# A change to a kernel

A Trainium2 kernel in Tile. Each change is traced through the code before it is run; then its result is given, and at the end why.

## The inputs

The reference program's inputs, by name, type and shape:

~~~text
x: float32 [2708, 128]
adj: float32 [2708, 2708]
L0_gnn_W: float32 [128, 128]
L0_gnn_b: float32 [128]
L1_gnn_Wq: float32 [1024, 128]
L1_gnn_Wk: float32 [1024, 128]
L1_gnn_Wv: float32 [1024, 128]
L1_gnn_Wo: float32 [128, 1024]
L2_gnn_W_n: float32 [128, 128]
L2_gnn_b_n: float32 [128]
L2_gnn_W_c: float32 [128, 128]
L2_gnn_b_c: float32 [128]
L2_gnn_gamma: float32 [128]
L2_gnn_beta: float32 [128]
L3_gnn_weight: float32 [128, 128]
L3_gnn_bias: float32 [128]
L3_gnn_w1: float32 [128, 256]
L3_gnn_b1: float32 [128]
~~~

## The kernel

This version passes the check below. Parts that the changes do not touch are left out, as marked.

~~~python
from contextlib import ExitStack
from itertools import chain
import concourse.bass as bass
import concourse.tile as tile
from concourse import mybir
from concourse.masks import make_identity
from concourse._compat import with_exitstack
FP = mybir.dt.float32
AF = mybir.ActivationFunctionType
ALU = mybir.AluOpType
AX = mybir.AxisListType
PSUM = bass.MemoryType.PSUM
DRAM = bass.MemoryType.DRAM
P = 128
BF = mybir.dt.bfloat16
BK = 512
HEAD = 8
GRP = 4
SLOT = 32
KS = 16
SEG = 5
CAND = 8 * SEG
ROOM = (16, 9, 8, 7, 7, 7, 6, 6, 6, 5, 5, 5, 5, 4, 4, 4, 4, 3, 3, 3, 2, 2)
STAY = 8
I32 = mybir.dt.int32
# ... lines 26 to 56 left out
):
    nc = tc.nc
    N, C = x.shape
    assert C == P
    HD = wq.shape[0]
    assert HD == C * HEAD
    KC = HD // P
    NG = C // GRP
    rows = _cuts(N, P)
    NT = len(rows)
    NF = N // P
    REM = N - NF * P
    cols = _cuts(N, BK)
    NC = len(cols)
# ... lines 71 to 73 left out
    const = ctx.enter_context(tc.tile_pool(name="const", bufs=1))
    keep = ctx.enter_context(tc.tile_pool(name="keep", bufs=1))
    dram = ctx.enter_context(tc.tile_pool(name="dram", bufs=1, space=DRAM))
    ident = const.tile([P, P], FP, name="ident")
    make_identity(nc, ident)
    ones = const.tile([P, P], FP, name="ones")
    nc.gpsimd.memset(ones, 1.0)
    eps = const.tile([P, 1], FP, name="eps")
    nc.gpsimd.memset(eps, EPS)
    x_sb = keep.tile([P, NT, C], FP, name="x_sb")
    deg = keep.tile([P, NT], FP, name="deg")
# ... lines 85 to 90 left out
    for t, (r0, _) in enumerate(rows):
# ... lines 92 to 100 left out
    ovf = keep.tile([1, 1], I32, name="ovf")
# ... lines 102 to 108 left out
    def neighbours(t, sz, a, pool, seg0, at48):
        cv = pool.tile([P, 2, CAND], FP, name="n_cv")
        ci = pool.tile([P, CAND], I32, name="n_ci")
        for i, (c0, w) in enumerate(segs):
            nc.vector.max(cv[:sz, 0, 8 * i : 8 * i + 8], a[:sz, c0 : c0 + w])
        yield
        for i, (c0, w) in enumerate(segs):
# ... lines 116 to 119 left out
        for i in range(0, KS, 8):
            v = nval[:sz, t, i : i + 8]
            src = cv[:sz, i // 8]
# ... lines 123 to 155 left out
    def load_rows(eng, dst, src):
        if NF:
            eng.dma_start(dst[:, :NF], src[: NF * P].rearrange("(t p) c -> p t c", p=P))
        if REM:
            eng.dma_start(dst[:REM, NF], src[NF * P :])
    def store_rows(eng, dst, src):
        if NF:
            eng.dma_start(dst[: NF * P].rearrange("(t p) c -> p t c", p=P), src[:, :NF])
        if REM:
            eng.dma_start(dst[NF * P :], src[:REM, NF])
    load_rows(nc.sync, x_sb, x)
    def row_of(pool, src, name):
        r = pool.tile([1, src.shape[0]], FP, name=name)
        nc.sync.dma_start(r, src.rearrange("(o c) -> o c", o=1))
        return r
# ... lines 171 to 174 left out
    def transposed(pool, work, ps, src, name):
        r, c = src.shape
        nr, ncc = r // P, c // P
        nat = work.tile([P, nr, c], FP, name=f"{name}_nat", tag="w_nat")
        nc.sync.dma_start(nat, src.rearrange("(t p) c -> p t c", p=P))
        dst = pool.tile([P, ncc, r], FP, name=name)
        for j in range(ncc):
            for i0, iw in _cuts(nr, 4):
                pt = ps.tile([P, BK], FP, name="w_ps", tag="tr")
                for i in range(iw):
                    nc.tensor.transpose(
                        pt[:, i * P : (i + 1) * P], nat[:, i0 + i, j * P : (j + 1) * P], ident
                    )
                nc.vector.tensor_copy(dst[:, j, i0 * P : (i0 + iw) * P], pt[:, : iw * P])
        return dst
    def norm_relu(pool, ps, name):
        h = pool.tile([P, NT, C], FP, name=f"h_{name}")
        hT = pool.tile([C, N], FP, name=f"hT_{name}")
        mv = pool.tile([P, NT, 2], FP, name=f"mv_{name}")
        nc.gpsimd.memset(mv, 1.0)
        for t, (_, sz) in enumerate(rows):
            st = pool.tile([P, nc.vector.BN_STATS_DIM], FP, name="ln_st", tag="ln_st", bufs=3)
            nc.vector.bn_stats(st[:sz], x_sb[:sz, t])
            nc.vector.bn_aggr(mv[:sz, t], st[:sz])
        rstd = pool.tile([P, NT], FP, name=f"rstd_{name}")
        nc.scalar.activation(rstd, mv[:, :, 1], AF.Sqrt, bias=eps)
        nc.vector.reciprocal(rstd, rstd)
        for t, (_, sz) in enumerate(rows):
            nc.vector.tensor_scalar(
                h[:sz, t], x_sb[:sz, t], mv[:sz, t, 0:1], rstd[:sz, t : t + 1],
                ALU.subtract, ALU.mult,
            )
            nc.scalar.activation(h[:sz, t], h[:sz, t], AF.Relu)
        for t0, tw in _cuts(NT, 4):
            pt = ps.tile([P, BK], FP, name="ln_ps", tag="tr")
            s0 = rows[t0][0]
            w = rows[t0 + tw - 1][0] + rows[t0 + tw - 1][1] - s0
            for t in range(tw):
                sz = rows[t0 + t][1]
                nc.tensor.transpose(
                    pt[:, t * P : t * P + sz], h[:sz, t0 + t], ident[:sz, :sz]
                )
            nc.vector.tensor_copy(hT[:, s0 : s0 + w], pt[:, :w])
        return h, hT
    pre = ExitStack()
    bp = pre.enter_context(tc.tile_pool(name="l01", bufs=1))
    hT = bp.tile([C, N], FP, name="hT")
    with ExitStack() as ph:
        lp = ph.enter_context(tc.tile_pool(name="l0", bufs=1))
# ... lines 224 to 226 left out
        tp = ph.enter_context(tc.tile_pool(name="l0_adjT", bufs=STAY))
        ps = ph.enter_context(tc.tile_pool(name="l0_ps", bufs=3, space=PSUM))
        pm = ph.enter_context(tc.tile_pool(name="l0_pm", bufs=2, space=PSUM))
        pa = ph.enter_context(tc.tile_pool(name="l0_pa", bufs=1, space=PSUM))
        def weight_turned(src, name):
            nat = ap.tile([P, KC, C], FP, name=f"{name}_nat", tag="a_nat")
            nc.sync.dma_start(nat, src.rearrange("(t p) c -> p t c", p=P))
            dst = bp.tile([P, HD], FP, name=name)
# ... lines 235 to 243 left out
        def rows_of_adj(t):
            r0, sz = rows[t]
# ... lines 246 to 248 left out
        def turned(t, a, both):
            sz = rows[t][1]
            at = tp.tile([P, NT, P], FP, name="a_tr")
            for m0, mw in _cuts(NT, 4):
                pt = ps.tile([P, 4, P], FP, name="a_ps", tag="tr")
                whole = sum(rows[m0 + m][1] == P for m in range(mw))
                for m in range(mw):
                    c0, cw = rows[m0 + m]
# ... lines 257 to 268 left out
        mv = lp.tile([P, NT, 2], FP, name="mv_0")
        nc.gpsimd.memset(mv, 1.0)
        with tc.manual_schedule():
# ... lines 272 to 280 left out
            rstd = lp.tile([P, NT], FP, name="rstd_0")
# ... lines 282 to 284 left out
                pt = ps.tile([P, BK], FP, name="ln_ps", tag="tr")
# ... lines 286 to 334 left out
            for i, t in enumerate(order):
                r0, sz = rows[t]
# ... lines 337 to 348 left out
                if t in early:
                    found.append(neighbours(t, sz, a, np_, seg0, at48))
# ... lines 351 to 354 left out
                seen.append(t)
# ... lines 356 to 360 left out
            for t in stay:
                nc.vector.scalar_tensor_tensor(
                    x_sb[:, t], sums0[t // 4][:, t % 4], dinv[:, t : t + 1], x_sb[:, t],
                    ALU.mult, ALU.add,
# ... lines 365 to 367 left out
            def normed_rows(t0, tw):
                hg = hp.tile([P, 4, C], FP, name="h_1", bufs=2)
                for t in range(t0, t0 + tw):
                    sz = rows[t][1]
                    st = hp.tile([P, nc.vector.BN_STATS_DIM], FP, name="ln_st")
                    nc.vector.bn_stats(st[:sz], x_sb[:sz, t])
                    nc.vector.bn_aggr(mv[:sz, t], st[:sz])
                yield
                r = rs1[:, t0 : t0 + tw]
                nc.scalar.activation(r, mv[:, t0 : t0 + tw, 1], AF.Sqrt, bias=eps)
                yield
                nc.vector.reciprocal(r, r)
                for t in range(t0, t0 + tw):
                    sz = rows[t][1]
                    nc.vector.tensor_scalar(
                        hg[:sz, t - t0], x_sb[:sz, t], mv[:sz, t, 0:1], rs1[:sz, t : t + 1],
                        ALU.subtract, ALU.mult,
                    )
                for t in range(t0, t0 + tw):
                    sz = rows[t][1]
                    nc.scalar.activation(hg[:sz, t - t0], hg[:sz, t - t0], AF.Relu)
                yield
                pt = ps.tile([P, BK], FP, name="ln_ps", tag="tr")
                s0 = rows[t0][0]
                w = rows[t0 + tw - 1][0] + rows[t0 + tw - 1][1] - s0
                for t in range(t0, t0 + tw):
                    sz = rows[t][1]
                    o = (t - t0) * P
                    nc.tensor.transpose(pt[:, o : o + sz], hg[:sz, t - t0], ident[:sz, :sz])
                nc.scalar.copy(hT[:, s0 : s0 + w], pt[:, :w])
                yield
            def norm(n):
                for _ in range(n):
                    while normed and next(normed[0], "done") == "done":
                        normed.pop(0)
            groups = _cuts(NT, 4)
            while groups and sum(groups[0]) <= STAY:
                normed.append(normed_rows(*groups.pop(0)))
            def product(t):
                sz = rows[t][1]
                at = there.pop(t)
                po = pm.tile([P, C], FP, name="l0_o", tag="mm")
                for m, (_, mz) in enumerate(rows):
# ... lines 411 to 414 left out
            def added(t, po):
                sz = rows[t][1]
                nc.vector.scalar_tensor_tensor(
                    x_sb[:sz, t], po[:sz], dinv[:sz, t : t + 1], x_sb[:sz, t],
                    ALU.mult, ALU.add,
                )
                if groups and sum(groups[0]) == t + 1:
                    normed.append(normed_rows(*groups.pop(0)))
            def positive(t):
                at = there.pop(t)
                for i, a in enumerate((at[:, :NF], at[:REM, NF:])):
                    n = a.shape[0]
                    nc.scalar.activation(
                        junk[:n, : a.shape[1] * P].rearrange("p (t c) -> p t c", c=P),
                        a, AF.Relu, scale=-1.0, accum_out=below[:n, 2 * t + i : 2 * t + i + 1],
# ... lines 430 to 432 left out
            for t in range(STAY, NT):
                if t + 3 < NT:
                    nat.append(rows_of_adj(t + 3))
                a = nat[t - STAY]
                sz = rows[t][1]
                if t not in early:
                    found.append(neighbours(t, sz, a, np_, seg0, at48))
                    look(2)
                there[t] = turned(t, a, False)
                if t - STAY + 1 < STAY:
                    positive(t - STAY + 1)
                nc.scalar.activation(
                    junk[:sz], a[:sz], AF.Relu, scale=-1.0,
                    accum_out=below[:sz, 2 * t : 2 * t + 1],
                )
                if t > STAY:
                    pos[t - 1] = product(t - 1)
                if t - 2 in pos:
                    added(t - 2, pos.pop(t - 2))
                look(3)
                norm(2)
            pos[NT - 1] = product(NT - 1)
            added(NT - 2, pos.pop(NT - 2))
            while found:
                look(1)
# ... lines 458 to 463 stand in the diff
    qkv_d = dram.tile([N * (P - 1) + NT * P, QKV], FP, name="qkv_d")
    o_d = dram.tile([N * P, HEAD], FP, name="o_d")
    q_n = dram.tile([NT * P, C, HEAD], FP, name="q_n")
    kv_n = dram.tile([NT * P, C, 2 * HEAD], FP, name="kv_n")
    more_n = dram.tile([NT * P, C, VW], FP, name="more_n")
    o_g = dram.tile([NG, P, GRP * NT * VW], FP, name="o_g")
    WHOLE = N // NT
    LEFT = N - WHOLE * NT
    assert WHOLE < P and 0 < LEFT < NT
    def load_group(eng, dst, g):
        for i in range(GRP):
            r0 = (g * GRP + i) * N
            eng.dma_start(
                dst[:, i].rearrange("p t k -> p (t k)"),
                qkv_d[r0 : r0 + P * NT].rearrange("(p t) k -> p (t k)", t=NT),
            )
    def store_group(eng, g, src):
        flat = o_d[g * GRP * N : (g + 1) * GRP * N].rearrange("(i n) k -> i n k", n=N)
        even = WHOLE // 16 * 16
        for p0, p1, nt in ((0, even, NT), (even, WHOLE, NT), (WHOLE, WHOLE + 1, LEFT)):
            eng.dma_start(
                flat[:, p0 * NT : p0 * NT + (p1 - p0) * nt].rearrange(
                    "i (p t) k -> p i (t k)", t=nt
                ),
                src[p0:p1, :, :nt].rearrange("p i t k -> p i (t k)"),
            )
    def store_nodes(eng, dst, src):
        eng.dma_start(dst.rearrange("(p t) k -> p t k", t=NT), src)
    top = keep.tile([P, 4], FP, name="top")
    most2 = keep.tile([P, 2, C], FP, name="most2")
    x1_d = dram.tile([N, C], FP, name="x1_d")
    store_rows(nc.sync, x1_d, x_sb)
    def in_order(pool, ps):
        B = KS + 1
        cnt = pool.tile([P, NT], FP, name="s_cnt")
        on = pool.tile([P, NT, KS], FP, name="s_on")
        nc.vector.tensor_scalar(on, nval, 0.0, None, ALU.is_gt)
        nc.vector.reduce_sum(cnt, on, axis=AX.X)
        ki = pool.tile([P, B, NT], I32, name="s_ki")
        nc.gpsimd.iota(ki, pattern=[[-1, B], [0, NT]], base=KS, channel_multiplier=0)
        ui = pool.tile([P, P], I32, name="s_ui")
        nc.gpsimd.iota(ui, pattern=[[1, P]], base=0, channel_multiplier=-1)
# ... lines 506 to 508 left out
        nc.vector.tensor_scalar(up, up, 0.0, None, ALU.is_gt)
        is_in = pool.tile([P, B, NT], FP, name="s_in")
        nc.vector.tensor_copy(is_in, ki)
        nc.vector.tensor_tensor(
            is_in, is_in, cnt[:, None].to_broadcast([P, B, NT]), ALU.is_equal
# ... lines 514 to 517 left out
        pt = ps.tile([P, BK], FP, name="s_tot", tag="tr")
        nc.tensor.matmul(pt[:, :W], ones, flat_in, start=True, stop=True)
# ... lines 520 to 522 left out
        pt = ps.tile([P, BK], FP, name="s_pre", tag="tr")
# ... lines 524 to 529 left out
        while w < W:
            nc.vector.tensor_copy(b[:, :w], a[:, :w])
            nc.vector.tensor_tensor(b[:, w:], a[:, w:], a[:, : W - w], ALU.add)
# ... lines 533 to 535 left out
        nc.vector.tensor_tensor(a, a, pre, ALU.add)
        nc.vector.tensor_tensor(a, a, flat_in, ALU.mult)
        place = pool.tile([P, NT], FP, name="s_place")
        nc.vector.reduce_sum(
            place, a.rearrange("p (b t) -> p t b", t=NT), axis=AX.X
        )
        at = pool.tile([P, NT], I32, name="s_at")
        nc.vector.tensor_copy(at, place)
        yield
        for t, (_, sz) in enumerate(rows):
            nc.gpsimd.indirect_dma_start(
                out=list_d,
                out_offset=bass.IndirectOffsetOnAxis(ap=at[:sz, t : t + 1], axis=0),
                in_=rec[:sz, t],
                in_offset=None,
# ... lines 551 to 553 left out
    with ExitStack() as ph:
        lp = ph.enter_context(tc.tile_pool(name="l1p", bufs=1))
        so = ph.enter_context(tc.tile_pool(name="l1p_so", bufs=1))
        op = ph.enter_context(tc.tile_pool(name="l1o", bufs=1))
        ps = ph.enter_context(tc.tile_pool(name="l1p_ps", bufs=2, space=PSUM))
        pm = ph.enter_context(tc.tile_pool(name="l1p_pm", bufs=6, space=PSUM))
# ... lines 560 to 563 left out
        with tc.manual_schedule():
# ... lines 565 to 567 left out
            sort = in_order(so, ps)
            n = 0
            for t, (r0, sz) in enumerate(rows):
                ot = ots[t % 3]
                for i in range(3):
                    scale = (C**-0.5, 1.0, 1.0)[i]
# ... lines 574 to 612 left out
    def project_out(both, turn_bank, sum_bank, woT, t):
        r0, sz = rows[t]
# ... lines 615 to 619 left out
        pt = turn_bank()
# ... lines 621 to 642 left out
    with ExitStack() as ph:
        lp = ph.enter_context(tc.tile_pool(name="l1_c", bufs=1))
# ... lines 645 to 647 left out
        sm = ph.enter_context(tc.tile_pool(name="l1_sm", bufs=2))
# ... lines 649 to 656 left out
        cw = lp.tile([P, NT, KS], FP, name="c_w")
# ... lines 658 to 735 left out
        def prepare(g, got):
# ... lines 737 to 751 left out
            part = sm.tile([P, GRP, VW], FP, name="v_part")
# ... lines 753 to 808 left out
        def sorted_rows():
# ... lines 810 to 814 left out
            for t, room in enumerate(ROOM):
                c0 = min(room, KS - 1)
# ... lines 817 to 823 left out
        S = 1
        def from_neighbours():
# ... lines 826 to 829 left out
            todo = [(t, s0, w) for t in range(NT) for s0, w in _cuts(ROOM[t], S)]
            qs, kvs, cs, accs, dens = {}, {}, {}, {}, {}
            c_two = ps_c.tile([P, 2, S, C], FP, name="c_c")
            done = []
            def load(b):
                t, s0, w = todo[b]
                r0, sz = rows[t]
                if s0 == 0:
                    qs[t] = tm.tile([P, C, HEAD], FP, name="c_q", tag="c_q")
                    nc.gpsimd.indirect_dma_start(
                        out=qs[t][:sz].rearrange("p c k -> p (c k)"),
                        out_offset=None,
                        in_=q_n.rearrange("n c k -> n (c k)"),
                        in_offset=bass.IndirectOffsetOnAxis(ap=s_row[:sz, t], axis=0),
                    )
                kvs[b] = big.tile([P, S, C, 2, HEAD], FP, name="c_kv", tag="big")
                for e in range(w):
                    nc.gpsimd.indirect_dma_start(
                        out=kvs[b][:sz, e].rearrange("p c e k -> p (c e k)"),
                        out_offset=None,
                        in_=kv_n.rearrange("n c k -> n (c k)"),
                        in_offset=bass.IndirectOffsetOnAxis(
# ... lines 852 to 904 left out
            def store():
                while done:
# ... lines 907 to 914 left out
                    nc.gpsimd.indirect_dma_start(
                        out=more_n.rearrange("n c k -> n (c k)"),
                        out_offset=bass.IndirectOffsetOnAxis(ap=s_row[:sz, t], axis=0),
                        in_=acc[:sz].rearrange("p c k -> p (c k)"),
                        in_offset=None,
# ... lines 920 to 954 left out
        def normalise(g, ring):
            last = g == NG - 1
# ... lines 957 to 997 left out
        done = 0
        late = []
        for t, (r0, sz) in enumerate(rows):
# ... lines 1001 to 1024 left out
        def begin(summed):
# ... lines 1026 to 1028 left out
            last = norm and i == NG - 1
# ... lines 1030 to 1042 left out
        def step(n, summed):
# ... lines 1044 to 1048 left out
            wait = next(entry[0], None)
# ... lines 1050 to 1062 left out
        parts = [(0, mid), (mid, NT)]
# ... lines 1064 to 1094 left out
        def with_values(d, h):
            t0, t1 = parts[h]
# ... lines 1097 to 1135 left out
        def turn(d, c):
            h, t0, n = chunks[c]
# ... lines 1138 to 1142 left out
        def evaluate(d, c):
            h, t0, n = chunks[c]
# ... lines 1145 to 1164 left out
            nc.vector.reduce_sum(
                ros[g][:, t0 : t0 + n, i],
                z[:, :n],
                axis=AX.X,
            )
        def bounds():
# ... lines 1171 to 1180 left out
            nc.vector.tensor_reduce(top[:, 2:3], nval, axis=AX.XY, op=ALU.max)
            nc.vector.tensor_reduce(top[:, 3:4], nval, axis=AX.XY, op=ALU.min)
# ... lines 1183 to 1185 left out
            nc.vector.tensor_reduce(low, below, axis=AX.X, op=ALU.max)
            nc.vector.tensor_tensor(top[:, 3:4], top[:, 3:4], low, ALU.max)
            nc.vector.tensor_tensor(top[:, 3:4], top[:, 3:4], full, ALU.max)
            nc.vector.tensor_reduce(low, eighth, axis=AX.X, op=ALU.max)
            nc.vector.tensor_tensor(top[:, 3:4], top[:, 3:4], low, ALU.max)
            yield
            pt = ps_t.tile([P, BK], FP, name="g_tr", tag="tr")
            nc.tensor.transpose(pt[:4, :P], top, ident)
            t4 = sm.tile([4, 1], FP, name="top4")
            nc.vector.tensor_reduce(t4, pt[:4, :P], axis=AX.X, op=ALU.max)
            yield
            pt = ps_t.tile([P, BK], FP, name="g_tr", tag="tr")
            nc.tensor.transpose(pt[:1, :4], t4, ident[:4, :4])
# ... lines 1199 to 1204 left out
            nc.vector.tensor_scalar(bnd[:, 2:3], bnd[:, 2:3], float(MAX_ADJ), None, ALU.is_le)
            nc.vector.tensor_tensor(bnd[:, 4:5], bnd[:, 4:5], bnd[:, 2:3], ALU.mult)
            nc.vector.tensor_scalar(bnd[:, 1:2], bnd[:, 1:2], MOST**2, None, ALU.is_le)
            nc.vector.tensor_tensor(bnd[:, 4:5], bnd[:, 4:5], bnd[:, 1:2], ALU.mult)
            nc.vector.tensor_scalar(bnd[:, 5:6], bnd[:, 3:4], 0.0, None, ALU.is_le)
            nc.vector.tensor_scalar(ovf, bnd[:, 5:6], -1.0, 1.0, ALU.mult, ALU.add)
            yield
            pt = ps_t.tile([P, BK], FP, name="g_tr", tag="tr")
            nc.tensor.matmul(pt[:, :1], ones[0:1], bnd[:, 5:6], start=True, stop=True)
            nc.vector.tensor_copy(few, pt[:, :1])
            nc.vector.tensor_tensor(bnd[:, 4:5], bnd[:, 4:5], bnd[:, 5:6], ALU.mult)
            nc.vector.tensor_scalar(flag[:, 0:1], bnd[:, 4:5], -1.0, 1.0, ALU.mult, ALU.add)
            nc.vector.tensor_scalar(
                flag[:, 1:2], bnd[:, 4:5], -float(C), float(C), ALU.mult, ALU.add
            )
        limits = bounds()
        with tc.manual_schedule():
# ... lines 1222 to 1240 left out
            for d in range(D):
                asked = queries(d + 1) if d + 1 < D else iter(())
                for c in range(NCH):
                    if d + 2 < D and c == 0:
                        while len(got) <= (d + 2) // GRP:
                            run(soon.pop(0))
# ... lines 1247 to 1249 left out
                    if d + 2 < D:
                        for _ in range(5 if c < 2 else NCH * 3):
                            next(keyed, None)
# ... lines 1253 to 1255 left out
                    for _ in range(3 if c < 4 else NCH * 3):
                        next(asked, None)
# ... lines 1258 to 1264 left out
                        with_values(d + 2, int(c > 2))
                    if soon and next(soon[0], "done") == "done":
                        soon.pop(0)
                    n += 1
                    owed += PACE
                    while owed >= 1 and first is not None:
                        owed -= 1
                        if next(first, "done") == "done":
                            first = None
                    if first is None:
                        owed = 0
                        for _ in range(3):
                            step(n, max((d - 1) // GRP, 0))
                    if d >= D - 3:
                        next(limits, None)
                g = d // GRP
                if d % GRP == GRP - 1 and g < NG - 1:
                    sums(g, ros.pop(g))
                if (d + 2) % GRP == 0 and (d + 2) // GRP + 1 < NG:
                    soon.append(prepare((d + 2) // GRP + 1, got))
            for _ in limits:
                pass
            for e in under_way:
                e[1] = min(e[1], n)
# ... lines 1289 to 1294 stand in the diff
        ap = ph.enter_context(tc.tile_pool(name="l2_adj", bufs=4))
        natural = []
        def rows_of_adj2(t):
            r0, sz = rows[t]
            a = ap.tile([P, N], FP, name="a2")
            nc.sync.dma_start(a[:sz], adj[r0 : r0 + sz])
            natural.append(a)
# ... lines 1302 to 1323 stand in the diff
            gp = gh.enter_context(tc.tile_pool(name="l1g", bufs=1))
            gw = gh.enter_context(tc.tile_pool(name="l1g_w", bufs=2))
            g_l = gh.enter_context(tc.tile_pool(name="l1g_l", bufs=1, space=PSUM))
            g_t = gh.enter_context(tc.tile_pool(name="l1g_t", bufs=1, space=PSUM))
            g_o = gh.enter_context(tc.tile_pool(name="l1g_o", bufs=1, space=PSUM))
            once = nc.values_load(flag[:, 0:1], min_val=0, max_val=1)
            heads = nc.values_load(flag[:, 1:2], min_val=0, max_val=C)
            with tc.For_i(0, heads) as d:
                nat = []
                for at in (q_at, k_at, slice(2 * HEAD, QKV)):
                    a = gp.tile([P, NT, at.stop - at.start], FP, name=f"g_nat{len(nat)}")
                    load_rows(nc.sync, a, qkv_d[bass.ds(d * N, N), at])
                    nat.append(a)
                q, k, v = nat
                kT = gp.tile([HEAD, N], FP, name="g_kT")
                for t, (r0, sz) in enumerate(rows):
                    pt = g_t.tile([P, BK], FP, name="g_tr", tag="tr")
                    nc.tensor.transpose(pt[:HEAD, :sz], k[:sz, t], ident[:sz, :sz])
                    nc.vector.tensor_copy(kT[:, r0 : r0 + sz], pt[:HEAD, :sz])
                o = gp.tile([P, NT, HEAD], FP, name="g_o")
                for t, (r0, sz) in enumerate(rows):
                    an = gw.tile([P, N], FP, name="g_adj")
                    nc.sync.dma_start(an[:sz], adj[r0 : r0 + sz])
                    pt = g_t.tile([P, BK], FP, name="g_tr", tag="tr")
                    nc.tensor.transpose(pt[:HEAD, :sz], q[:sz, t], ident[:sz, :sz])
                    qT = gw.tile([HEAD, P], FP, name="g_qT")
                    nc.vector.tensor_copy(qT[:, :sz], pt[:HEAD, :sz])
                    pl = g_l.tile([P, NC, BK], FP, name="g_l")
                    for c, (c0, cw) in enumerate(cols):
                        nc.tensor.matmul(
                            pl[:sz, c, :cw], qT[:, :sz], kT[:, c0 : c0 + cw], start=True, stop=True
                        )
                        nc.vector.scalar_tensor_tensor(
                            an[:sz, c0 : c0 + cw],
                            pl[:sz, c, :cw],
                            0.5,
                            an[:sz, c0 : c0 + cw],
                            ALU.mult,
                            ALU.add,
                        )
                    mx = gw.tile([P, 1], FP, name="g_mx")
                    nc.vector.tensor_reduce(mx[:sz], an[:sz], axis=AX.X, op=ALU.max)
                    nc.vector.tensor_scalar_mul(mx[:sz], mx[:sz], -2.0)
                    nc.scalar.activation(an[:sz], an[:sz], AF.Exp, bias=mx[:sz], scale=2.0)
                    po = g_o.tile([P, VW], FP, name="g_acc")
                    for m, (m0, mz) in enumerate(rows):
                        pt = g_t.tile([P, BK], FP, name="g_tr", tag="tr")
                        nc.tensor.transpose(
                            pt[:mz, :sz], an[:sz, m0 : m0 + mz], ident[:sz, :sz]
# ... lines 1373 to 1379 left out
                    nc.vector.reciprocal(rs[:sz], po[:sz, HEAD:])
                    nc.vector.tensor_scalar_mul(o[:sz, t], po[:sz, :HEAD], rs[:sz])
                store_rows(nc.sync, o_d[bass.ds(d * N, N)], o)
            with tc.For_i(0, once):
                load_rows(nc.sync, x_sb, x1_d)
                woT = load_wo(gp, gp, g_t, "wo")
                for t in range(NT):
# ... lines 1387 to 1390 left out
                    for _ in project_out(
                        both,
                        lambda: g_l.tile([P, NC, BK], FP, name="g_l"),
# ... lines 1394 to 1398 left out
        ps = ph.enter_context(tc.tile_pool(name="l2_ps", bufs=2, space=PSUM))
        h, hT = norm_relu(lp, ps, "2")
        ag = lp.tile([C, N], FP, name="ag")
        with tc.tile_pool(name="l2_pa", bufs=1, space=PSUM) as pa:
            pg = pa.tile([C, NC, BK], FP, name="pg")
            for t, (r0, sz) in enumerate(rows):
                if t >= len(natural):
                    rows_of_adj2(t)
                a = natural[t]
                for c, (c0, cw) in enumerate(cols):
                    nc.tensor.matmul(
                        pg[:, c, :cw], h[:sz, t], a[:sz, c0 : c0 + cw],
                        start=t == 0, stop=t == NT - 1,
                    )
            for c, (c0, cw) in enumerate(cols):
                nc.vector.tensor_tensor(
                    ag[:, c0 : c0 + cw], pg[:, c, :cw], diB[:, c0 : c0 + cw], ALU.mult
                )
        y = lp.tile([C, N], FP, name="y2")
        st = lp.tile([C, NC, nc.vector.BN_STATS_DIM], FP, name="bn_st")
        for c, (c0, cw) in enumerate(cols):
            py = ps.tile([P, BK], FP, name="y_ps", tag="tr")
            nc.tensor.matmul(
                py[:, :cw], wnT[:, 0], ag[:, c0 : c0 + cw], start=True, stop=False
            )
            nc.tensor.matmul(
                py[:, :cw], wcT[:, 0], hT[:, c0 : c0 + cw], start=False, stop=True
            )
            nc.scalar.activation(y[:, c0 : c0 + cw], py[:, :cw], AF.Identity, bias=bias)
            nc.vector.bn_stats(st[:, c], y[:, c0 : c0 + cw])
        mv = lp.tile([C, 2], FP, name="bn_mv")
        nc.vector.bn_aggr(mv, st.rearrange("p c k -> p (c k)"))
# ... lines 1431 to 1481 stand in the diff
                nc.gpsimd.indirect_dma_start(
                    out=g[:sz, i],
                    out_offset=None,
                    in_=gate_d,
                    in_offset=bass.IndirectOffsetOnAxis(ap=idx[:sz, i : i + 1], axis=0),
                )
            z = pool.tile([P, KS, C], FP, name="z")[:, :k]
            nc.vector.tensor_tensor(
                z[:sz], g[:sz, :, :C], own[:sz, None].to_broadcast([sz, k, C]), ALU.add
            )
            nc.scalar.activation(z[:sz], z[:sz], AF.Sigmoid)
            c = pool.tile([P, KS], FP, name="c")[:, :k]
            nc.vector.reduce_sum(c[:sz], z[:sz], axis=AX.X)
            nc.vector.tensor_tensor(c[:sz], c[:sz], val[:sz], ALU.mult)
            nc.vector.tensor_tensor(
                z[:sz], g[:sz, :, C:], c[:sz, :, None].to_broadcast([sz, k, C]), ALU.mult
            )
            return z
        nc.vector.tensor_scalar_mul(s_val, s_val, few)
        with tc.tile_pool(name="l3_more", bufs=2) as mp, tc.tile_pool(
            name="l3_once", bufs=1
        ) as m1, tc.tile_pool(name="l3_mps", bufs=1, space=PSUM) as ps:
# ... lines 1504 to 1513 stand in the diff
                for t, (r0, sz) in enumerate(rows):
                    key = mp.tile([P, N], FP, name="key")
# ... lines 1516 to 1576 stand in the diff
                    mT = mp.tile([C, P], FP, name="more_T")
                    nc.vector.tensor_copy(mT[:, :sz], pt[:, :sz])
# ... lines 1579 to 1586 stand in the diff
            t, ot = ready.pop(0)
            sz = rows[t][1]
            nc.gpsimd.indirect_dma_start(
                out=out,
                out_offset=bass.IndirectOffsetOnAxis(ap=s_row[:sz, t], axis=0),
                in_=ot[:sz],
                in_offset=None,
            )
        sm = ph.enter_context(tc.tile_pool(name="l3_sm", bufs=2))
        ps = ph.enter_context(tc.tile_pool(name="l3_ps", bufs=3, space=PSUM))
        pm = ph.enter_context(tc.tile_pool(name="l3_pm", bufs=3, space=PSUM))
        for t, (_, sz) in enumerate(rows):
            row = bass.IndirectOffsetOnAxis(ap=s_row[:sz, t], axis=0)
            own = gp.tile([P, 2 * C], FP, name="own")
            nc.gpsimd.indirect_dma_start(
                out=own[:sz], out_offset=None, in_=own_d, in_offset=row
            )
            k = ROOM[t]
            z = gated(gp, own[:, :C], sz, s_nbr[:, t], s_val[:, t, :k], k)
            pu = ps.tile([C, P], FP, name="sup_ps")
            for i in range(k):
                nc.tensor.matmul(
                    pu[:, :sz], z[:sz, i], ident[:sz, :sz], start=i == 0, stop=i == k - 1
                )
            su = sm.tile([C, P], FP, name="sup")
            nc.scalar.copy(su[:, :sz], pu[:, :sz])
            po = pm.tile([P, C], FP, name="l3_o")
            nc.tensor.matmul(po[:sz], su[:, :sz], w3_sb, start=True, stop=False)
            nc.tensor.matmul(po[:sz], ones[0:1, :sz], b3_sb, start=False, stop=True)
            ot = gp.tile([P, C], FP, name="o3")
            nc.vector.tensor_tensor(ot[:sz], own[:sz, C:], po[:sz], ALU.add)
            ready.append((t, ot))
# ... lines 1619 to 1622 left out
_INS = [
    "x", "adj", "L0_gnn_W", "L0_gnn_b", "L1_gnn_Wq", "L1_gnn_Wk", "L1_gnn_Wv", "L1_gnn_Wo",
# ... lines 1625 to 1627 left out
def kernel(**inputs):
# ... lines 1629 to 1635 left out
    for name in _INS:
        a = _np.ascontiguousarray(inputs[name])
        arrays[f"in_{name}_dram"] = a
        args.append(
# ... lines 1640 to 1643 left out
    args.append(
# ... lines 1645 to 1650 left out
~~~

## The check

Each version is built for the chip and then run in the instruction-level simulator with its race detector on. The run must end, and the outputs must be finite and agree with the reference within bounds. A version can fail by a data race, a semaphore race, a deadlock, NaN or inf, wrong values, a read of memory that it has not written, or a refusal by the build. The simulator fills memory that was never written with NaN and refuses most reads of bytes that still belong to an earlier tile. Tile gives a tile its slot at its first write; tiles of one tag take their slots in the order in which the code first writes them, while other ready work may be reordered; a deadlock over slots is found when the kernel is built.

## Change 1, to the kernel above

~~~diff
--- before.py
+++ after.py
@@ -458,6 +458,12 @@
             added(NT - 1, pos.pop(NT - 1))
             while normed:
                 norm(1)
+    di_d = dram.tile([N, 1], FP, name="di_d")
+    di = keep.tile([P, NT, 1], FP, name="di")
+    nc.vector.tensor_scalar(di[:, :, 0], deg, 0.0, None, ALU.is_equal)
+    nc.vector.tensor_tensor(di[:, :, 0], di[:, :, 0], deg, ALU.add)
+    nc.vector.reciprocal(di[:, :, 0], di[:, :, 0])
+    store_rows(nc.sync, di_d, di)
     VW = HEAD + 1
     QKV = 3 * HEAD + 1
     q_at, k_at, v_at = (slice(i * HEAD, (i + 1) * HEAD) for i in range(3))
@@ -1289,6 +1295,12 @@
             while beside or under_way:
                 if not step(n, NG):
                     n += 1
+    gate_d = dram.tile([N + 1, 2 * C], FP, name="gate_d")
+    own_d = dram.tile([N, 2 * C], FP, name="own_d")
+    l3 = ctx.enter_context(tc.tile_pool(name="l3", bufs=1))
+    w3_sb = l3.tile([C, C], FP, name="w3_sb")
+    b3_sb = l3.tile([1, C], FP, name="b3_sb")
+    b1B = l3.tile([P, C], FP, name="b1B")
     with ExitStack() as ph:
         lp = ph.enter_context(tc.tile_pool(name="l2", bufs=1))
         wk_pool = ph.enter_context(tc.tile_pool(name="l2w", bufs=2))
@@ -1302,22 +1314,19 @@
         with tc.tile_pool(name="l2_ps0", bufs=2, space=PSUM) as ps:
             wnT = transposed(lp, wk_pool, ps, wn2, "wnT")
             wcT = transposed(lp, wk_pool, ps, wc2, "wcT")
+            w1T = transposed(l3, wk_pool, ps, w1, "w1T")
+            nc.sync.dma_start(w3_sb, w3)
+            nc.sync.dma_start(b3_sb, b3.rearrange("(o c) -> o c", o=1))
+            nc.sync.dma_start(b1B, b1.partition_broadcast(P))
             bias = column_of(lp, bn2, "bn2_sb")
             bc_sb = column_of(lp, bc2, "bc2_sb")
             g_sb = column_of(lp, gamma, "g_sb")
             be_sb = column_of(lp, beta, "be_sb")
             nc.vector.tensor_tensor(bias, bias, bc_sb, ALU.add)
-            di = lp.tile([P, NT], FP, name="di")
-            nc.vector.tensor_scalar(di, deg, 0.0, None, ALU.is_equal)
-            nc.vector.tensor_tensor(di, di, deg, ALU.add)
-            nc.vector.reciprocal(di, di)
             diB = lp.tile([P, N], FP, name="diB")
-            for t, (r0, sz) in enumerate(rows):
-                dg = lp.tile([P, P], FP, name="dg", tag="dg", bufs=2)
-                nc.vector.tensor_scalar_mul(dg[:sz, :sz], ident[:sz, :sz], di[:sz, t : t + 1])
-                pd = ps.tile([P, BK], FP, name="d_ps", tag="tr")
-                nc.tensor.matmul(pd[:, :sz], ones[:sz], dg[:sz, :sz], start=True, stop=True)
-                nc.scalar.copy(diB[:, r0 : r0 + sz], pd[:, :sz])
+            nc.sync.dma_start(
+                diB, di_d.rearrange("n o -> (o n)").partition_broadcast(P)
+            )
         for t in range(min(4, NT)):
             rows_of_adj2(t)
         with ExitStack() as gh:
@@ -1431,51 +1440,100 @@
         rstd = lp.tile([C, 1], FP, name="bn_rstd")
         nc.scalar.activation(rstd, mv[:, 1:2], AF.Sqrt, bias=eps)
         nc.vector.reciprocal(rstd, rstd)
-        for c, (c0, cw) in enumerate(cols):
-            yc = y[:, c0 : c0 + cw]
-            nc.vector.tensor_scalar(yc, yc, mv[:, 0:1], rstd, ALU.subtract, ALU.mult)
-            nc.scalar.activation(yc, yc, AF.Relu, bias=be_sb, scale=g_sb)
-            for t, (r0, sz) in enumerate(rows):
-                if c0 <= r0 < c0 + cw:
-                    pt = ps.tile([P, BK], FP, name="y_tr", tag="tr")
-                    nc.tensor.transpose(pt[:sz, :C], y[:, r0 : r0 + sz], ident)
-                    nc.vector.tensor_tensor(x_sb[:sz, t], x_sb[:sz, t], pt[:sz, :C], ALU.add)
-    gate_d = dram.tile([N + 1, 2 * C], FP, name="gate_d")
-    own_d = dram.tile([N, 2 * C], FP, name="own_d")
+        shift = lp.tile([C, 1], FP, name="shift")
+        nc.vector.tensor_tensor(rstd, rstd, g_sb, ALU.mult)
+        nc.vector.tensor_tensor(shift, mv[:, 0:1], rstd, ALU.mult)
+        nc.vector.tensor_tensor(shift, be_sb, shift, ALU.subtract)
+        with tc.tile_pool(name="l3_g4", bufs=NC) as g4, tc.tile_pool(
+            name="l3_ln", bufs=2, space=PSUM
+        ) as p_ln, tc.tile_pool(name="l3_ab", bufs=2, space=PSUM) as p_ab, tc.manual_schedule():
+            z1 = g4.tile([1, 2 * C], FP, name="tab_z", bufs=1)
+            nc.vector.memset(z1, 0.0)
+            nc.sync.dma_start(gate_d[N : N + 1], z1)
+            def column(c):
+                c0, cw = cols[c]
+                t0 = c0 // P
+                part = [(t - t0, rows[t][1]) for t in range(t0, min(t0 + BK // P, NT))]
+                whole = sum(sz == P for _, sz in part)
+                parts = [(0, whole, P)] if whole else []
+                parts += [(i, i + 1, sz) for i, sz in part if sz < P]
+                yc = y[:, c0 : c0 + cw]
+                nc.scalar.activation(yc, yc, AF.Relu, bias=shift, scale=rstd)
+                yield
+                pt = ps.tile([P, 4, C], FP, name="y_tr", tag="tr")
+                for i, sz in part:
+                    nc.tensor.transpose(
+                        pt[:sz, i], yc[:, i * P : i * P + sz], ident
+                    )
+                xg = x_sb[:, t0 : t0 + len(part)]
+                own = g4.tile([P, 4, 2, C], FP, name="own4")
+                tab = g4.tile([P, 4, 2, C], FP, name="tab4")
+                for a, b, sz in parts:
+                    nc.vector.tensor_tensor(xg[:sz, a:b], xg[:sz, a:b], pt[:sz, a:b], ALU.add)
+                st3 = g4.tile([P, 4, nc.vector.BN_STATS_DIM], FP, name="st3")
+                mv3 = g4.tile([P, 4, 2], FP, name="mv3")
+                nc.gpsimd.memset(mv3, 1.0)
+                for i, sz in part:
+                    nc.vector.bn_stats(st3[:sz, i], xg[:sz, i])
+                    nc.vector.bn_aggr(mv3[:sz, i], st3[:sz, i])
+                for a, b, sz in parts:
+                    nc.gpsimd.tensor_copy(own[:sz, a:b, 1], xg[:sz, a:b])
+                yield
+                rs3 = g4.tile([P, 4], FP, name="rs3")
+                nc.scalar.activation(rs3, mv3[:, :, 1], AF.Sqrt, bias=eps)
+                yield
+                nc.vector.reciprocal(rs3, rs3)
+                for i, sz in part:
+                    nc.vector.tensor_scalar(
+                        tab[:sz, i, 1], xg[:sz, i], mv3[:sz, i, 0:1], rs3[:sz, i : i + 1],
+                        ALU.subtract, ALU.mult,
+                    )
+                yield
+                for a, b, sz in parts:
+                    nc.scalar.activation(tab[:sz, a:b, 1], tab[:sz, a:b, 1], AF.Relu)
+                yield
+                pt = p_ln.tile([P, BK], FP, name="ln_ps", tag="tr")
+                for i, sz in part:
+                    nc.tensor.transpose(
+                        pt[:, i * P : i * P + sz], tab[:sz, i, 1], ident[:sz, :sz]
+                    )
+                hT3 = g4.tile([C, BK], FP, name="hT3", bufs=3)
+                nc.scalar.copy(hT3[:, :cw], pt[:, :cw])
+                yield
+                pw = p_ab.tile([P, 4, 2, C], FP, name="ab_ps")
+                for i, sz in part:
+                    nc.tensor.matmul(
+                        pw[:sz, i].rearrange("p a c -> p (a c)"),
+                        hT3[:, i * P : i * P + sz],
+                        w1T.rearrange("p a c -> p (a c)"),
+                        start=True,
+                        stop=True,
+                    )
+                yield
+                for a, b, sz in parts:
+                    nc.scalar.copy(tab[:sz, a:b, 0], pw[:sz, a:b, 0])
+                    nc.vector.tensor_tensor(
+                        own[:sz, a:b, 0],
+                        pw[:sz, a:b, 1],
+                        b1B[:sz, None].to_broadcast([sz, b - a, C]),
+                        ALU.add,
+                    )
+                for a, b, sz in parts:
+                    n0 = c0 + a * P
+                    for dst, src in ((gate_d, tab), (own_d, own)):
+                        nc.sync.dma_start(
+                            dst[n0 : n0 + (b - a - 1) * P + sz].rearrange(
+                                "(t p) k -> p t k", p=sz
+                            ),
+                            src[:sz, a:b].rearrange("p t a c -> p t (a c)"),
+                        )
+                yield
+            going, todo = [], list(range(NC))
+            while going or todo:
+                if todo:
+                    going.append(column(todo.pop(0)))
+                going = [g for g in going if next(g, "done") != "done"]
     with ExitStack() as ph:
-        lp = ph.enter_context(tc.tile_pool(name="l3", bufs=1))
-        w3_sb = lp.tile([C, C], FP, name="w3_sb")
-        nc.sync.dma_start(w3_sb, w3)
-        b3_sb = row_of(lp, b3, "b3_sb")
-        b1_sb = row_of(lp, b1, "b1_sb")
-        bn = lp.tile([P, NT, C], FP, name="bn")
-        more = lp.tile([P, NT, C], FP, name="more")
-        nc.gpsimd.memset(more, 0.0)
-        with tc.tile_pool(name="l3w", bufs=1) as wk_pool, tc.tile_pool(
-            name="l3_pw", bufs=4, space=PSUM
-        ) as ps, tc.tile_pool(name="l3_tab", bufs=4) as tp:
-            w1T = transposed(lp, wk_pool, ps, w1, "w1T")
-            h, hT = norm_relu(lp, ps, "3")
-            for t, (r0, sz) in enumerate(rows):
-                pw = ps.tile([P, BK], FP, name="ab_ps", tag="tr")
-                nc.tensor.matmul(
-                    pw[:sz, : 2 * C],
-                    hT[:, r0 : r0 + sz],
-                    w1T.rearrange("p a c -> p (a c)"),
-                    start=True,
-                    stop=False,
-                )
-                nc.tensor.matmul(
-                    pw[:sz, C : 2 * C], ones[0:1, :sz], b1_sb, start=False, stop=True
-                )
-                g = tp.tile([P, 2, C], FP, name="tab")
-                nc.scalar.copy(g[:sz, 0], pw[:sz, :C])
-                nc.scalar.copy(g[:sz, 1], h[:sz, t])
-                nc.vector.tensor_copy(bn[:sz, t], pw[:sz, C : 2 * C])
-                nc.sync.dma_start(gate_d[r0 : r0 + sz], g[:sz].rearrange("p a c -> p (a c)"))
-            z = tp.tile([1, 2 * C], FP, name="tab_z")
-            nc.vector.memset(z, 0.0)
-            nc.sync.dma_start(gate_d[N : N + 1], z)
         def gated(pool, own, sz, idx, val, k):
             g = pool.tile([P, KS, 2 * C], FP, name="g")[:, :k]
             for i in range(k):
@@ -1504,10 +1562,14 @@
             revj = m1.tile([P, N], FP, name="revj")
             last = m1.tile([P, NT], FP, name="last")
             count = m1.tile([P, NT], FP, name="count")
-            nc.vector.memset(last, float(N + 1))
-            nc.vector.memset(count, 0.0)
             adj_flat = adj.rearrange("n m -> (n m)").rearrange("(e o) -> e o", o=1)
+            more = m1.tile([P, NT, C], FP, name="more")
+            bn = m1.tile([P, NT, 2 * C], FP, name="bn")
             with tc.For_i(0, nc.values_load(ovf, min_val=0, max_val=1)):
+                nc.vector.memset(last, float(N + 1))
+                nc.vector.memset(count, 0.0)
+                nc.gpsimd.memset(more, 0.0)
+                load_rows(nc.sync, bn, own_d)
                 ri = mp.tile([P, N], I32, name="key")
                 nc.gpsimd.iota(ri, pattern=[[-1, N]], base=N, channel_multiplier=0)
                 nc.vector.tensor_copy(revj, ri)
@@ -1516,61 +1578,60 @@
                     nc.sync.dma_start(key[:sz], adj[r0 : r0 + sz])
                     nc.vector.tensor_scalar(key[:sz], key[:sz], 0.0, None, ALU.not_equal)
                     nc.vector.reduce_sum(count[:sz, t : t + 1], key[:sz], axis=AX.X)
-            most = mp.tile([P, 1], FP, name="most")
-            nc.vector.tensor_reduce(most, count, axis=AX.X, op=ALU.max)
-            pt = ps.tile([P, BK], FP, name="most_ps", tag="most_ps")
-            nc.tensor.transpose(pt[:1, :P], most, ident)
-            n_f = mp.tile([1, 1], FP, name="n_f")
-            nc.vector.tensor_reduce(n_f, pt[:1, :P], axis=AX.X, op=ALU.max)
-            nc.vector.tensor_scalar_add(n_f, n_f, 7.0)
-            n_i = mp.tile([1, 1], I32, name="n_i")
-            nc.vector.tensor_copy(n_i, n_f)
-            nc.vector.tensor_scalar(n_i, n_i, 3, None, ALU.logical_shift_right)
-            rounds = nc.values_load(n_i, min_val=0, max_val=N // 8 + 1)
-            with tc.For_i(0, rounds):
-                for t, (r0, sz) in enumerate(rows):
-                    key = mp.tile([P, N], FP, name="key")
-                    nc.sync.dma_start(key[:sz], adj[r0 : r0 + sz])
-                    nc.vector.scalar_tensor_tensor(
-                        key[:sz], key[:sz], 0.0, revj[:sz], ALU.not_equal, ALU.mult
-                    )
-                    nc.vector.scalar_tensor_tensor(
-                        key[:sz], key[:sz], last[:sz, t : t + 1], key[:sz], ALU.is_lt, ALU.mult
-                    )
-                    m = mp.tile([P, 8], FP, name="key_m")
-                    nc.vector.max(m[:sz], key[:sz])
-                    nc.vector.tensor_copy(last[:sz, t : t + 1], m[:sz, 7:8])
-                    f = mp.tile([P, 8], FP, name="col_f")
-                    idx = mp.tile([P, 8], I32, name="idx")
-                    ent = mp.tile([P, 8], I32, name="ent")
-                    val = mp.tile([P, 8], FP, name="val")
-                    nc.vector.tensor_scalar(f[:sz], m[:sz], -1.0, float(N), ALU.mult, ALU.add)
-                    nc.vector.tensor_copy(idx[:sz], f[:sz])
-                    row = mp.tile([P, 1], I32, name="row_i")
-                    nc.gpsimd.iota(row, pattern=[[0, 1]], base=r0, channel_multiplier=1)
-                    base = mp.tile([P, 1], FP, name="row_f")
-                    nc.vector.tensor_copy(base, row)
-                    nc.vector.tensor_scalar_mul(base, base, float(N))
-                    nc.vector.tensor_scalar(
-                        f[:sz], f[:sz], base[:sz], float(N * N - 1), ALU.add, ALU.min
-                    )
-                    nc.vector.tensor_copy(ent[:sz], f[:sz])
-                    for i in range(8):
-                        nc.gpsimd.indirect_dma_start(
-                            out=val[:sz, i : i + 1],
-                            out_offset=None,
-                            in_=adj_flat,
-                            in_offset=bass.IndirectOffsetOnAxis(ap=ent[:sz, i : i + 1], axis=0),
+                most = mp.tile([P, 1], FP, name="most")
+                nc.vector.tensor_reduce(most, count, axis=AX.X, op=ALU.max)
+                pt = ps.tile([P, BK], FP, name="most_ps", tag="most_ps")
+                nc.tensor.transpose(pt[:1, :P], most, ident)
+                n_f = mp.tile([1, 1], FP, name="n_f")
+                nc.vector.tensor_reduce(n_f, pt[:1, :P], axis=AX.X, op=ALU.max)
+                nc.vector.tensor_scalar_add(n_f, n_f, 7.0)
+                n_i = mp.tile([1, 1], I32, name="n_i")
+                nc.vector.tensor_copy(n_i, n_f)
+                nc.vector.tensor_scalar(n_i, n_i, 3, None, ALU.logical_shift_right)
+                rounds = nc.values_load(n_i, min_val=0, max_val=N // 8 + 1)
+                with tc.For_i(0, rounds):
+                    for t, (r0, sz) in enumerate(rows):
+                        key = mp.tile([P, N], FP, name="key")
+                        nc.sync.dma_start(key[:sz], adj[r0 : r0 + sz])
+                        nc.vector.scalar_tensor_tensor(
+                            key[:sz], key[:sz], 0.0, revj[:sz], ALU.not_equal, ALU.mult
                         )
-                    nc.vector.tensor_scalar(m[:sz], m[:sz], 0.0, None, ALU.is_gt)
-                    nc.vector.tensor_tensor(val[:sz], val[:sz], m[:sz], ALU.mult)
-                    z = gated(mp, bn[:, t], sz, idx, val, 8)
-                    e = mp.tile([P, C], FP, name="extra")
-                    nc.vector.reduce_sum(
-                        e[:sz], z[:sz].rearrange("p k c -> p c k"), axis=AX.X
-                    )
-                    nc.vector.tensor_tensor(more[:sz, t], more[:sz, t], e[:sz], ALU.add)
-            with tc.For_i(0, nc.values_load(ovf, min_val=0, max_val=1)):
+                        nc.vector.scalar_tensor_tensor(
+                            key[:sz], key[:sz], last[:sz, t : t + 1], key[:sz], ALU.is_lt, ALU.mult
+                        )
+                        m = mp.tile([P, 8], FP, name="key_m")
+                        nc.vector.max(m[:sz], key[:sz])
+                        nc.vector.tensor_copy(last[:sz, t : t + 1], m[:sz, 7:8])
+                        f = mp.tile([P, 8], FP, name="col_f")
+                        idx = mp.tile([P, 8], I32, name="idx")
+                        ent = mp.tile([P, 8], I32, name="ent")
+                        val = mp.tile([P, 8], FP, name="val")
+                        nc.vector.tensor_scalar(f[:sz], m[:sz], -1.0, float(N), ALU.mult, ALU.add)
+                        nc.vector.tensor_copy(idx[:sz], f[:sz])
+                        row = mp.tile([P, 1], I32, name="row_i")
+                        nc.gpsimd.iota(row, pattern=[[0, 1]], base=r0, channel_multiplier=1)
+                        base = mp.tile([P, 1], FP, name="row_f")
+                        nc.vector.tensor_copy(base, row)
+                        nc.vector.tensor_scalar_mul(base, base, float(N))
+                        nc.vector.tensor_scalar(
+                            f[:sz], f[:sz], base[:sz], float(N * N - 1), ALU.add, ALU.min
+                        )
+                        nc.vector.tensor_copy(ent[:sz], f[:sz])
+                        for i in range(8):
+                            nc.gpsimd.indirect_dma_start(
+                                out=val[:sz, i : i + 1],
+                                out_offset=None,
+                                in_=adj_flat,
+                                in_offset=bass.IndirectOffsetOnAxis(ap=ent[:sz, i : i + 1], axis=0),
+                            )
+                        nc.vector.tensor_scalar(m[:sz], m[:sz], 0.0, None, ALU.is_gt)
+                        nc.vector.tensor_tensor(val[:sz], val[:sz], m[:sz], ALU.mult)
+                        z = gated(mp, bn[:, t, :C], sz, idx, val, 8)
+                        e = mp.tile([P, C], FP, name="extra")
+                        nc.vector.reduce_sum(
+                            e[:sz], z[:sz].rearrange("p k c -> p c k"), axis=AX.X
+                        )
+                        nc.vector.tensor_tensor(more[:sz, t], more[:sz, t], e[:sz], ALU.add)
                 for t, (r0, sz) in enumerate(rows):
                     pt = ps.tile([P, BK], FP, name="more_ps", tag="most_ps")
                     nc.tensor.transpose(pt[:, :sz], more[:sz, t], ident[:sz, :sz])
@@ -1579,8 +1640,7 @@
                     pt = ps.tile([P, BK], FP, name="more_ps", tag="most_ps")
                     nc.tensor.matmul(pt[:sz, :C], mT[:, :sz], w3_sb, start=True, stop=True)
                     nc.vector.tensor_tensor(x_sb[:sz, t], x_sb[:sz, t], pt[:sz, :C], ALU.add)
-        store_rows(nc.sync, own_d[:, :C], bn)
-        store_rows(nc.sync, own_d[:, C:], x_sb)
+                store_rows(nc.sync, own_d[:, C:], x_sb)
         gp = ph.enter_context(tc.tile_pool(name="l3_g", bufs=4))
         ready = []
         def scatter():
~~~

### Trace

1. The diff, hunk by hunk.
 - After layer 0: `di_d` (DRAM `[N, 1]`) and `di` (`keep`, `[P, NT, 1]`) are added; `di` is computed from `deg` and stored on sync.
 - After layer 1: `gate_d` and `own_d` move up; pool `l3` on `ctx` holds `w3_sb`, `b3_sb`, `b1B`.
 - Layer 2 weights: `w1T` is built into `l3` through tag `w_nat`; `diB` comes from one broadcast DMA instead of matmuls.
 - Layer 2 tail: `column(c)` generators replace the normalise/transposes and the layer 3 table code; pools `l3_g4`, `l3_ln`, `l3_ab` are added, under `manual_schedule`.
 - Overflow part: `last`, `count`, `more`, `bn`, the round count, the rounds loop and the final store go inside one `For_i(0, ovf)`; `more` and `bn` move to `m1`.

2. Sizes. `ROOM` has 22 entries zipped with `rows`, so NT is taken as 22. Then 2688 < N <= 2816, and `_cuts(N, 512)` gives NC = 6. With REM as the short last tile (20 rows is used as an example, N = 2708), columns 0 to 4 are 512 wide and column 5 is 148 wide.

3. `di`. Does it read unwritten bytes of `deg`? The old code made the same whole-tile read, `nc.vector.tensor_scalar(di, deg, ...)`, only later. Could `deg` be unfinished at the new place? `dinv` is used in `added` before this point, so the degrees should be known there, but the writing lines are left out. Tile orders the read after writes already traced. `store_rows(nc.sync, di_d, di)` writes rows 0..2687 from `[128, 21, 1]` and 2688..2707 from `di[:REM, NF]`; no padding is stored. Runs are 4 bytes: 2688 descriptors over 16 engines is 168 each, far under the 65,535 in the Trainium skill's DMA page.

4. `diB`. `di_d.rearrange("n o -> (o n)")` is a unit-step run of N, broadcast to 128 partitions; the destination is `[P, N]`. Both stores write `di_d` before it in program order, and Tile places the DMA waits. The old matmul gave diB[p, n] = di of node n; the new one gives the same. Removed `dg` and `pd` have no other reader in the printed lines.

5. `w1T`. The third `w_nat` tile takes a slot of two; the earlier tile's readers are transposes traced before it. The old use was `w1T.rearrange("p a c -> p (a c)")` with 2C columns, so `dst` is `[P, 2, 128]`. The same holds now, in a pool that outlives layer 2. `b1B` receives `b1` on all partitions, which replaces the `ones` times `b1_sb` matmul.

6. Batch-norm fold. `rstd` becomes rstd*g; `shift` = mean*rstd*g, then be - shift. The activation gives Relu(y*rstd*g + be - mean*rstd*g). The old pair gave Relu(g*(y - mean)*rstd + be). Equal. The order of operands in `be_sb, shift, ALU.subtract` closes the sign.

7. PSUM. `l2_ps` has one tag `tr`, 2 banks. `l3_ln` has 2. `pw` is `[P, 4, 2, C]` = 4096 bytes, two banks, with bufs=2: 4. Sum 8 of 8. `l2_pa` (6 banks) has closed with its `with`; `l2_ps0` and the `gh` pools are closed too. It fits exactly.

8. Matmuls into `pw`. Each output is 256 fp32, 1 KiB: i = 0, 1 in the first bank, 2, 3 in the second. No output crosses a bank. Does `start=True` at i = 1 harm i = 0? The Trainium skill's PSUM page says the flag clears bits, not data, and each group is a single matmul, so nothing later accumulates. Closed.

9. Evacuation of `pw`. ScalarE reads `pw[:sz, a:b, 0]` and VectorE reads `pw[:sz, a:b, 1]`, in the same banks. Read against read does collide on the chip by that same page. Both accesses are to one tile, and Tile serializes any same-bank pair of two engines within a tensor. A read across two banks is one instruction of 512 elements, which TRN2 allows.

10. Pipeline by hand. Column c runs stage s in round c + s, older columns first. Round 0: column 0 Relu. Round 1: column 0 transposes, column 1 Relu. Round 6: column 0 fills `pw`, column 1 fills `hT3`. Last: column 5 stores in round 12. Slots: `hT3` of column 3 (round 8) needs column 0's, read in round 6. `pw` of column 2 (round 8) needs column 0's, read in round 7. `ln_ps` and `y_tr` are written and read within one stage. `own4`, `tab4`, `st3`, `mv3`, `rs3` have six slots for six columns. Every release stands earlier in program order than its taker, so no queue waits on something behind it.

11. Short column. Column 5: `part` = [(0, 128), (1, 20)], `whole` = 1, `parts` = [(0, 1, 128), (1, 2, 20)]. The y transposes write `pt[:128, 0]` and `pt[:20, 1]`; the add reads exactly those. `mv3` is set to 1.0 in full, so `rs3` over `[P, 4]` reads written bytes. `hT3[:, :148]` copies 128 + 20 transposed columns, all written. The matmul at i = 1 reads 128..147. Stores: `n0` = 2560 with 128 rows, then 2688 with `p=20`, t = 1. A middle column, 2: n0 = 1024, rows 1024..1535. Together they cover N rows, and `z1` writes row N of `gate_d`.

12. Operand legality. GpSimd only touches `mv3`, `own`, `xg`, all SBUF. VectorE takes one PSUM input at most. Partition starts are all 0, so the two-quadrant hang does not arise. `own[:, 0]` = b-part + b1 and `own[:, 1]` = x; `tab` = (a-part, Relu of norm). The later reads `own[:, :C]`, `own[:, C:]`, `g[:, :, :C]`, `g[:, :, C:]` match.

13. SBUF in this phase: `l3_g4` is 2 * 24,576 + 6,144 + 1,024 and under 1.5 KiB of small tiles, about 57 KiB. `l2` is about 54 KiB, `l2_adj` 43 KiB, `x_sb` 11 KiB, weights a few. Near 170 KiB plus unseen `keep` tiles, against about 208. The exact sum cannot be formed; some margin shows.

14. Overflow loop. With `ovf` = 0 nothing in it runs. Is anything read outside that only it writes? `more`, `bn`, `last`, `count`, `revj` have readers only inside. `own_d` has column stores already, so the gathers of `own` read written rows. With `ovf` = 1: memsets come first, `load_rows(nc.sync, bn, own_d)` fills rows `[:sz]`, `gated` reads `bn[:, t, :C]` at `[:sz]`; `x_sb` is updated and `own_d[:, C:]` rewritten, WAR with the load tracked by Tile.

15. `rounds = nc.values_load(n_i, ...)` now stands inside a dynamic loop with a nested `For_i`. Tiles crossing the inner boundary (`revj`, `last`, `more`, `bn`) are bufs=1 in `m1` with a single writer chain; `most_ps` is released by the `n_f` reduce before the loop and by each `more_ps` reader after. Nesting is permitted, at register cost. No cycle appears.

16. Names: `lp` of the old layer 3 held `w3_sb`, `b3_sb`, `bn`, `more`, `w1T`; each is now in `l3` or `m1`, and the printed final loop uses only `w3_sb`, `b3_sb`. `norm_relu` still serves layer 2.

17. Weighing. No certain fault was found. The riskiest new access is the pair of reads of `pw` by ScalarE and VectorE, closed by Tile's same-bank serialization; next come the exact 8-bank fit and the nested loop with a loaded bound. The remaining doubt is unseen `keep` space and builder limits on nesting. The forecast is a pass.

Verdict before the run: it passes the check (chance of passing: 79 in 100).

### Result

The version passed the check. It also gave the right result on a Trainium2 chip.

## Why change 1 passed

A near version deadlocked:

~~~text
DeadlockException: Deadlock detected!
Tile own4_30599 (needed by I-30613, InstTensorCopy from kernel.py::1480) is waiting for a slot of tag 'own4' (without tag= or offset=, a tile's tag is its name) of pool 'l3_g4' (bufs=3); all of that tag's slots are held by own4_30519, own4_30542, own4_30570.
If the tiles on a line above must be live at the same time, raise bufs= for their tag or give some of them another tag.
  line 1707, in kernel: with _tile.TileContext(nc) as tc:
~~~

From that version to this one:

~~~diff
--- before.py
+++ after.py
@@ -1445,5 +1445,5 @@
         nc.vector.tensor_tensor(shift, mv[:, 0:1], rstd, ALU.mult)
         nc.vector.tensor_tensor(shift, be_sb, shift, ALU.subtract)
-        with tc.tile_pool(name="l3_g4", bufs=3) as g4, tc.tile_pool(
+        with tc.tile_pool(name="l3_g4", bufs=NC) as g4, tc.tile_pool(
             name="l3_ln", bufs=2, space=PSUM
         ) as p_ln, tc.tile_pool(name="l3_ab", bufs=2, space=PSUM) as p_ab, tc.manual_schedule():
@@ -1498,5 +1498,5 @@
                         pt[:, i * P : i * P + sz], tab[:sz, i, 1], ident[:sz, :sz]
                     )
-                hT3 = g4.tile([C, BK], FP, name="hT3")
+                hT3 = g4.tile([C, BK], FP, name="hT3", bufs=3)
                 nc.scalar.copy(hT3[:, :cw], pt[:, :cw])
                 yield
~~~

The easiest place to break is slot count in `l3_g4`. The driver `going.append(column(todo.pop(0)))` starts one column per round. `own4` is first written in the second stage, by `nc.gpsimd.tensor_copy(own[:sz, a:b, 1], xg[:sz, a:b])`, and last read by the store in the eighth. Column c holds it from round c+1 to c+7. Column 5 takes its slot in round 6, one round before column 0's store, so all six are live together. `bufs=NC` supplies six (NC is 6 for 22 row tiles).

With `bufs=3`, column 3 asks in round 4 while columns 0 to 2 hold all slots. The message says this: `own4_30599`, needed by an InstTensorCopy, waits behind three held tiles. The likely cycle is on the queues: column 4's `nc.gpsimd.memset(mv3, 1.0)` stands behind that copy on Pool, column 4's `bn_aggr` waits for it, and column 0's later VectorE add into `own`, which its store needs, stands behind `bn_aggr`.

The rule comes from the code and the message: tiles live together need that many slots. `tab4` is held from c+3 to c+7. When column 3 takes its slot in round 6, one round before column 0's stores, four are live, one more than three slots; whether that alone would deadlock was not run.

The trace in hindsight. Step 10 decided it: six slots for six columns, each release before its taker. Its round numbers recount correctly, though it never counted how long `own4` lives.

Step 2's "zipped with `rows`" is not in the printed code, which has `enumerate(ROOM)`. Its "N <= 2816" is only loose: `assert WHOLE < P` already excludes 2816.

Step 12 is false: "GpSimd only touches `mv3`, `own`, `xg`"; the diff also has `nc.gpsimd.memset(more, 0.0)`, still SBUF.

Step 17 ranked the `pw` reads as riskiest; the near version failed on `own4` slots.

Step 3 rested on left-out lines for `deg`. Step 13 rested on unprinted `keep` tiles and an unprinted `BN_STATS_DIM`. The pass settles the doubts over space, the eight-bank fit and building the nested loop.

To carry over. When a loop is turned into staggered generators under a manual schedule, count for each tag the rounds from first write to last read, and compare the columns live together with `bufs`.
